# A change to a kernel

A Trainium2 kernel in raw Bass. Each change is traced through the code before it is run; then its result is given, and at the end why.

## The inputs

From the reference program:

~~~python
kernel_name = 'mk_flamingo_gated_d1_seqx_r4_56dd21'
~~~

The reference program's inputs, by name, type and shape:

~~~text
x: float32 [4, 512, 256]
ctx_768: float32 [4, 1601, 192]
g_xattn: float32 [1]
g_ffn: float32 [1]
L0_xattn_Wq: float32 [256, 256]
L0_xattn_bq: float32 [256]
L0_xattn_Wk: float32 [192, 256]
L0_xattn_bk: float32 [256]
L0_xattn_Wv: float32 [192, 256]
L0_xattn_bv: float32 [256]
L0_xattn_W1: float32 [256, 512]
L0_xattn_b1: float32 [512]
L0_xattn_W2: float32 [512, 256]
L0_xattn_b2: float32 [256]
L0_ffn_Wg_s: float32 [512, 256]
L0_ffn_Wu_s: float32 [512, 256]
L0_ffn_Wd_s: float32 [256, 512]
L0_ffn_Wg: float32 [8, 512, 256]
L0_ffn_Wu: float32 [8, 512, 256]
L0_ffn_Wd: float32 [8, 256, 512]
L0_ffn_Wr: float32 [8, 256]
L0_ffn_rb: float32 [8]
~~~

## The kernel

This version passes the check below. Parts that the changes do not touch are left out, as marked.

~~~python
from contextlib import ExitStack
import numpy as np
import concourse.bass as bass
from concourse import mybir
ALU = mybir.AluOpType
ACT = mybir.ActivationFunctionType
AX = mybir.AxisListType
F32 = mybir.dt.float32
F32R = mybir.dt.float32r
I32 = mybir.dt.int32
U32 = mybir.dt.uint32
P = 128
B, N, D = 4, 512, 256
M, C = 1601, 192
H, HD = 16, 16
F1 = 512
E = 8
# ... lines 18 to 20 left out
NT = N // P
TT = B * NT
MT = (M + P - 1) // P
MP = 1604
KCH = MP // 4
VJOBS = (MT + 1) // 2
SCH = 402
UNITS = B * H // 4
# ... lines 29 to 31 left out
NBLK = (TOP * B * N - E) // P + E
NXB = 4
NYG = 4
EARLY = 10
GATHER_ORDER = list(range(EARLY, TT)) + list(range(EARLY))
LAST = slice(TT - NT, TT)
AT_LOGITS, AT_RANKS = 1, 2
STK = 3 * HD
# ... lines 40 to 48 stand in the diff
        return i
    return i - NBLK if i >= EARLY + NBLK else None
def key_rows(mt):
    return min(P, M - mt * P)
def schedule():
    def scores(u):
        return [("S", u, p, t, q) for p in range(2) for t in range(NT) for q in range(4)]
    def x_jobs(b):
        return [("XT", b, dt) for dt in range(2)], [("Q", b, dt) for dt in range(2)]
# ... lines 58 to 61 left out
    chunks = [[] for _ in range(UNITS * MT)]
    early = scores(0)
    for u in range(1, UNITS):
        start = MT * (u - 1) - LEAD
        for n, chunk in enumerate(scores(u)):
            at = start + n * MT // len(scores(u))
            if at < 0:
                early.append(chunk)
            else:
                chunks[at].append(chunk)
    others = [[] for _ in range(UNITS * MT)]
    for u in range(UNITS):
        b, hg = divmod(u, 4)
        at = {mt: others[MT * u + mt] for mt in range(MT)}
        if u > 0:
            at[2].append(("SUM", u - 1))
            at[4].append(("DIV", u - 1))
        if u + 1 < UNITS:
            at[MT - LEAD].append(("MX", u + 1))
        if hg == 0 and b > 0:
            for f, mt in enumerate((7, 8, 9, 11)):
                at[mt].append(("W1", b - 1, f))
            at[12].append(("W2", b - 1, 0))
        if hg == 1 and b > 0:
            at[0].append(("W2", b - 1, 1))
        if hg == 1 and b + 1 < B:
            xt, q = x_jobs(b + 1)
            for mt, job in zip((1, 3, 5, 6, 7, 8, 9, 11, 12), xt + q + k_jobs(b + 1)):
                at[mt].append(job)
        if hg == 2 and b + 1 < B:
            for mt, job in zip((0, 1, 3, 5, 6, 7, 8, 9, 11, 12), k_jobs(b + 1)[5:] + v_jobs(b + 1)):
                at[mt].append(job)
        if u == UNITS - 1:
            for n in range(B - 1):
                for mt, job in zip((3 * n + 5, 3 * n + 6, 3 * n + 7), (("XT2", n, 0), ("XT2", n, 1), ("LG", n))):
                    at[min(mt, MT - 1)].append(job)
    xt, q = x_jobs(0)
    first = k_jobs(0) + xt + q + v_jobs(0)
    b = B - 1
    last = ([("SUM", UNITS - 1), ("DIV", UNITS - 1)] + [("W1", b, f) for f in range(F1 // P)] +
            [("W2", b, 0), ("W2", b, 1)])
    return first, early, [(m // MT, m % MT, chunks[m], others[m]) for m in range(UNITS * MT)], last
def build(nc, I, O):
    with ExitStack() as whole:
        def kept(name, shape):
            return whole.enter_context(nc.sbuf_tensor(name, shape, F32))
        x1 = kept("x1", [P, TT, D])
        stats, mv = kept("stats", [P, TT, 6]), kept("mv", [P, TT, 2])
        veps, power, rstd = kept("veps", [P, TT]), kept("power", [P, TT]), kept("rstd", [P, TT])
        tg = kept("tg", [P, 2])
        ident = kept("ident", [P, P])
        xg_dram = nc.dram_tensor("sorted_x", (NBLK * P, D), F32).ap()
        yg_dram = nc.dram_tensor("sorted_y", (NBLK * P, D), F32).ap()
        parts = kept("parts", [P, 4 * (N + MP)])
        cold = kept("cold", [P, 2 * MP])
        xn2 = parts[:, 0:TT * D].rearrange("p (t d) -> p t d", d=D)
        xn2T = parts[:, TT * D:2 * TT * D].rearrange("p (k n) -> p k n", k=2)
        wgu_s = cold[:, 0:4 * F2].rearrange("p (k n) -> p k n", k=2)
        wd_s = cold[:, 4 * F2:4 * F2 + FK * D].rearrange("p (k n) -> p k n", k=FK)
        wr, rb = kept("wr", [P, 2, E]), kept("rb", [P, E])
        logit = kept("logit", [P, TT, E])
        shared = (xn2, xn2T, wgu_s, wd_s, wr, rb, logit)
        attention(nc, I, x1, stats, mv, veps, power, rstd, tg, ident, xg_dram, parts, cold, shared)
        experts(nc, I, O, x1, stats, mv, veps, power, rstd, tg, ident, xg_dram, yg_dram, shared)
def load_expert(sp, I, e, gu, down, done):
    for k in range(2):
        rows = slice(k * P, (k + 1) * P)
        sp.dma_start(gu[:, k, 0:F2], I["WgT"][e, rows, :]).then_inc(done, 16)
        sp.dma_start(gu[:, k, F2:2 * F2], I["WuT"][e, rows, :]).then_inc(done, 16)
    sp.dma_start(down, I["WdT"][e].rearrange("(k p) n -> p k n", p=P)).then_inc(done, 16)
def rstd_on_pool(nc, pool, tiles, mv, veps, rstd, power, ready, at, done, before):
    n = tiles.stop - tiles.start
    pool.wait_ge(ready, at)
    nc.gpsimd.tensor_scalar(veps[:, tiles], mv[:, tiles, 1], EPS, None, ALU.add).then_inc(done, 1)
    pool.wait_ge(done, before + 1)
    nc.gpsimd.tensor_tensor(rstd[:, tiles], veps[:, tiles], power[:, 0:n], ALU.pow).then_inc(done, 1)
def attention(nc, I, x1, stats, mv, veps, power, rstd, tg, ident, xg_dram,
              parts, cold, shared):
    xn2, xn2T, wgu_s, wd_s, wr, rb, logit = shared
# ... lines 141 to 162 stand in the diff
        def sb(name, shape, dt=F32):
# ... lines 164 to 171 stand in the diff
        wq = sb("wq", [P, 2, D])
        wk0, wk1 = sb("wk0", [P, D]), sb("wk1", [P, D])
        wv0, wv1 = sb("wv0", [P, D]), sb("wv1", [P, D])
        bq, bk, b1 = sb("bq", [P, 2]), sb("bk", [P, 2]), sb("b1", [P, F1 // P])
        b2 = sb("b2", [P, D])
        w1 = sb("w1", [P, 2, F1])
        w2 = sb("w2", [P, F1 // P, D])
        c0, c1 = cold[:, 0:MP], cold[:, MP:2 * MP]
        xn = sb("xn", [P, NT, D])
# ... lines 181 to 183 left out
        vp = sb("vp", [P, 2, MT, H, VW])
        kst = [sb(f"kst{i}", [P, 2, MP], F32R) for i in range(NKB)]
        qst = [sb(f"qst{i}", [P, 2, N], F32R) for i in range(NKB)]
        zeros = sb("zeros", [P, D])
        mpart = sb("mpart", [P, 4, NT, 4])
        mx = sb("mx", [P, 4, NT])
        mneg = sb("mneg", [16, P], F32R)
        probs = sb("probs", [P, NPB, 4, N])
        osb = sb("osb", [P, N])
        rden = sb("rden", [P, NT, 4])
        rspread = sb("rspread", [P, NT, 4, 32])
# ... lines 195 to 201 stand in the diff
        padded = sem("padded")
        packed = [sem("packed0"), sem("packed1")]
        pool_ready = sem("pool_ready")
        var_ready, rstd_ready = sem("var_ready"), sem("rstd_ready")
        tanh_done = sem("tanh_done")
        spread_ready = sem("spread_ready")
        hi_ready = sem("hi_ready")
        xn_ready = sem("xn_ready")
        s_full, s_free = sem("s_full"), sem("s_free")
        job_full, free_act, free_dve = sem("job_full"), sem("free_act"), sem("free_dve")
        dve_part = sem("dve_part")
        stack_loaded = [[sem(f"stack_loaded{i}_{p}") for p in range(2)] for i in range(NKB)]
        row_loaded = [sem(f"row_loaded{i}") for i in range(NKB)]
        mx_ready = sem("mx_ready")
# ... lines 216 to 222 stand in the diff
        block = ctx.enter_context(nc.Block())
        @block.sync
        def _(sp):
            def load_x(b):
                sp.dma_start(x1[:, b * NT:(b + 1) * NT, :],
                             I["x"][b].rearrange("(t p) d -> p t d", p=P)).then_inc(x_loaded[b], 16)
            def load_ctx(b):
                if b > 0:
                    sp.wait_ge(job_full, count(("V", b - 1, VJOBS - 1)))
                for dst, r0, r1 in ((c0, 0, P), (c1, P, C)):
# ... lines 233 to 235 left out
            for b in range(B):
                load_x(b)
            def pack(u):
                sp.wait_ge(free_dve, freed["DIV", u])
                b, hg = divmod(u, 4)
                if hg == 0 and b > 0:
                    sp.wait_ge(job_full, count(("W1", b - 1, F1 // P - 1)))
                for h in range(4):
                    at = 64 * (hg % 2) + HD * h
                    sp.dma_start(onc[at:at + HD, hg // 2, :], on[32 * h:32 * h + HD, u % 2, :]).then_inc(packed[u % 2], 16)
            def load_stacks(u):
                b, hg = divmod(u, 4)
                sp.wait_ge(free_dve, max(freed["K", b, 1, 3], freed["Q", b, 1]))
                if u >= NKB:
                    sp.wait_ge(st_full, 4 * MT * (u - NKB + 1))
                for p in range(2):
                    loaded = stack_loaded[u % NKB][p]
                    for j in range(2):
                        head = 4 * hg + 2 * p + j
                        dt, r = head // 8, HD * (head % 8)
                        both, third = slice(64 * j, 64 * j + 2 * HD), slice(64 * j + 2 * HD, 64 * j + STK)
                        sp.dma_start(kst[u % NKB][both, p, :].bitcast(F32),
                                     kc[r:r + HD, dt].bitcast(F32)).then_inc(loaded, 16)
                        sp.dma_start(qst[u % NKB][both, p, :].bitcast(F32),
                                     qc[r:r + HD, dt, 0:1, :].to_broadcast([HD, 2, N]).bitcast(F32)).then_inc(loaded, 16)
                        sp.dma_start(kst[u % NKB][third, p, :].bitcast(F32),
                                     kc[r:r + HD, dt, 0, :].bitcast(F32)).then_inc(loaded, 16)
                        sp.dma_start(qst[u % NKB][third, p, :].bitcast(F32),
                                     qc[r:r + HD, dt, 1, :].bitcast(F32)).then_inc(loaded, 16)
# ... lines 265 to 271 stand in the diff
            sp.dma_start(xg_dram.rearrange("(j p) d -> p j d", p=P),
                         zeros[:, None, :].to_broadcast([P, NBLK, D])).then_inc(zeroed, 16)
            load_stacks(0)
            load_stacks(1)
            load_rows(0)
            load_ctx(1)
            for u in range(UNITS):
                b, hg = divmod(u, 4)
                if u + 2 < UNITS:
# ... lines 281 to 283 left out
                if u + 1 < UNITS:
                    load_rows(u + 1)
                if hg == 2 and b + 2 < B:
                    load_ctx(b + 2)
                if u == UNITS - 2:
                    sp.wait_ge(job_full, count(("V", B - 1, VJOBS - 1)))
                    load_expert(sp, I, E, wgu_s, wd_s, ws_loaded)
            pack(UNITS - 1)
# ... lines 292 to 294 left out
        def _(pool):
            nc.gpsimd.memset(power[:], -0.5)
            nc.gpsimd.memset(ident[:], 0.0).then_inc(pool_ready, 1)
            nc.gpsimd.memset(sel[:], 0.0).then_inc(pool_ready, 1)
            pool.wait_ge(pool_ready, 2)
            nc.gpsimd.affine_select(out=ident[:], in_=ident[:], compare_op=ALU.not_equal, fill=1.0, base=0,
                                    pattern=[[-1, P]], channel_multiplier=1).then_inc(pool_ready, 1)
            nc.gpsimd.affine_select(out=sel[:], in_=sel[:], compare_op=ALU.not_equal, fill=1.0, base=-HD,
                                    pattern=[[-32, 4]], channel_multiplier=1).then_inc(pool_ready, 1)
# ... lines 304 to 325 stand in the diff
                             (bk[:], I["bk"]),
                             (wq[:], I["Wq"].rearrange("(k p) n -> p k n", p=P)),
                             (bq[:], I["bq"])):
                act.dma_start(dst, src).then_inc(qk_loaded, 16)
            act.wait_ge(padded, 2)
            for dst, src in ((wv0[:], I["Wv"][0:P, :]), (wv1[0:C - P, :], I["Wv"][P:C, :]),
                             (wv1[C - P:C - P + 1, :], I["bv"].partition_broadcast(1)),
                             (w1[:], I["W1"].rearrange("(k p) n -> p k n", p=P)),
                             (w2[:], I["W2"].rearrange("(k p) n -> p k n", p=P)),
                             (b1[:], I["b1"]),
                             (b2[:], I["b2"].partition_broadcast(P)),
# ... lines 337 to 340 left out
                act.dma_start(dst, src).then_inc(w_loaded, 16)
            act.wait_ge(qk_loaded, 16 * QK_LOADS)
            def take_pv(u):
                act.wait_ge(pv_done, MT * (u + 1))
                if u > 0:
                    act.wait_ge(free_dve, freed["DIV", u - 1])
# ... lines 347 to 353 stand in the diff
                        u = 4 * b - 1
                        for loaded in stack_loaded[u % NKB]:
                            act.wait_ge(loaded, STACK_LOADS * (u // NKB + 1))
                    act.wait_ge(job_full, count(job))
                    nc.scalar.activation(qc[:, dt, 0, :], slot, ACT.Identity, bias=bq[:, dt:dt + 1]
                                         ).then_inc(hi_ready, 1)
                elif kind == "K":
                    _, b, dt, q = job
                    act.wait_ge(job_full, count(job))
                    nc.scalar.activation(kc[:, dt, 0, q * KCH:(q + 1) * KCH], slot[:, 0:KCH], ACT.Identity,
                                         bias=bk[:, dt:dt + 1]).then_inc(hi_ready, 1)
                elif kind == "XT":
                    if b > 0:
                        act.wait_ge(job_full, count(("Q", b - 1, 1)))
                    act.wait_ge(job_full, count(job))
                    nc.scalar.activation(xnT[:, job[2], :], slot, ACT.Copy).then_inc(free_act, 1)
                elif kind == "V":
                    _, b, g = job
# ... lines 372 to 375 left out
                    act.wait_ge(job_full, count(job))
                    nc.scalar.activation(vp[0:w, b % 2, 2 * g:2 * g + mts, :, 0:HD],
                                         slot[0:w, 0:mts * D].rearrange("p (m h d) -> p m h d", h=H, d=HD), ACT.Copy
                                         ).then_inc(free_act, 1)
                elif kind == "W1":
                    f = job[2]
                    if b > 0:
                        act.wait_ge(job_full, count(("W2", b - 1, 1)))
                    act.wait_ge(job_full, count(job))
                    nc.scalar.activation(h1[:, f, :], slot, ACT.Relu, bias=b1[:, f:f + 1]).then_inc(free_act, 1)
            for job in first:
                take(job)
            act.wait_ge(w_loaded, 16 * W_LOADS)
            nc.scalar.activation(tg[:], gates[:], ACT.Tanh).then_inc(tanh_done, 1)
            for u, mt, _, jobs in steps:
                w, m = key_rows(mt), MT * u + mt
                for h in range(4):
# ... lines 393 to 399 stand in the diff
                            take(job)
                if mt == 0 and u > 0:
                    take_pv(u - 1)
            take_pv(UNITS - 1)
            for job in last_jobs:
# ... lines 405 to 420 stand in the diff
                    pe.wait_ge(xn_ready, NT * (b + 1))
                    for t in range(NT):
                        last = nc.tensor.transpose(slot[:, t * P:(t + 1) * P], xn[:, t, dt * P:(dt + 1) * P], ident[:])
                elif kind == "Q":
                    _, b, dt = job
                    pe.wait_ge(free_act, freed["XT", b, 1])
                    for k in range(2):
                        last = nc.tensor.matmul(slot, wq[:, k, dt * P:(dt + 1) * P], xnT[:, k, :],
                                                start=(k == 0), stop=(k == 1))
                elif kind == "K":
                    _, b, dt, q = job
                    pe.wait_ge(ctx_loaded, 64 * (b + 1))
                    for k, (w, c) in enumerate(((wk0, c0), (wk1, c1))):
                        last = nc.tensor.matmul(slot[:, 0:KCH], w[:, dt * P:(dt + 1) * P],
                                                c[:, q * KCH:(q + 1) * KCH], start=(k == 0), stop=(k == 1))
                elif kind == "V":
                    _, b, g = job
                    if (b, g) == (0, 0):
                        pe.wait_ge(w_loaded, 16 * W_LOADS)
                    for mt in range(2 * g, min(2 * g + 2, MT)):
                        w, i = key_rows(mt), mt % 2
                        for k, (c, wv) in enumerate(((c0, wv0), (c1, wv1))):
                            last = nc.tensor.matmul(slot[0:w, i * D:(i + 1) * D], c[:, mt * P:mt * P + w], wv[:, :],
                                                    start=(k == 0), stop=(k == 1))
                elif kind == "MX":
                    pe.wait_ge(mx_ready, job[1] + 1)
                    last = nc.tensor.transpose(slot[0:16, 0:P], mx[:].rearrange("p h t -> p (h t)"), ident[:])
                elif kind == "SUM":
                    pe.wait_ge(pv_free, job[1] + 2)
                    for t in range(NT):
                        last = nc.tensor.matmul(slot[:, 4 * t:4 * t + 4], osb[:, t * P:(t + 1) * P],
                                                sel[:], start=True, stop=True)
                elif kind == "DIV":
                    pe.wait_ge(spread_ready, job[1] + 1)
                    for t in range(NT):
                        last = nc.tensor.matmul(slot[:, t * P:(t + 1) * P],
                                                rspread[:, t].rearrange("p h j -> p (h j)"),
                                                ident[:], start=True, stop=True)
                elif kind == "XT2":
                    _, b, k = job
                    pe.wait_ge(xn2_ready, NT * (b + 1))
                    for t in range(NT):
                        last = nc.tensor.transpose(slot[:, t * P:(t + 1) * P],
                                                   xn2[:, b * NT + t, k * P:(k + 1) * P], ident[:])
                elif kind == "LG":
                    b = job[1]
                    pe.wait_ge(free_dve, freed["XT2", b, 1])
                    for t in range(NT):
                        at = (b * NT + t) * P
                        for k in range(2):
                            last = nc.tensor.matmul(slot[:, t * E:(t + 1) * E], xn2T[:, k, at:at + P],
                                                    wr[:, k, :], start=(k == 0), stop=(k == 1))
                elif kind == "W1":
                    _, b, f = job
                    for half in range(2):
                        pe.wait_ge(packed[half], 64 * 2 * (b + 1))
                    for k in range(2):
                        last = nc.tensor.matmul(slot, w1[:, k, f * P:(f + 1) * P], onc[:, k, :],
                                                start=(k == 0), stop=(k == 1))
                elif kind == "W2":
                    _, b, half = job
                    pe.wait_ge(free_act, freed["W1", b, F1 // P - 1])
                    for i in range(2):
                        t = 2 * half + i
                        for k in range(F1 // P):
                            last = nc.tensor.matmul(slot[:, i * D:(i + 1) * D], h1[:, k, t * P:(t + 1) * P],
                                                    w2[:, k, :], start=(k == 0), stop=(k == F1 // P - 1))
                last.then_inc(job_full, 1)
            def score(pair):
                _, u, p, t, q = pair
# ... lines 491 to 501 stand in the diff
                w, idx = key_rows(mt), 4 * (MT * u + mt) + h
                if mt == 0 and h == 0:
# ... lines 504 to 511 stand in the diff
                b, hg = divmod(u, 4)
                w = key_rows(mt)
                pe.wait_ge(exp_done, 4 * (m + 1))
# ... lines 515 to 522 stand in the diff
            pe.wait_ge(padded, 3)
            pe.wait_ge(qk_loaded, 16 * QK_LOADS)
            for job in first:
                do(job)
            for pair in early[:2 * 16]:
                score(pair)
            do(("MX", 0))
            for pair in early[2 * 16:]:
                score(pair)
            pe.wait_ge(free_dve, freed["MX", 0])
            pe.wait_ge(free_act, freed["V", 0, VJOBS - 1])
            for u, mt, chunk, jobs in steps:
                for pair in chunk[0:1]:
# ... lines 536 to 547 stand in the diff
            for job in last_jobs:
                do(job)
        @block.vector
        def _(dve):
            parts = [0]
            def own(ins):
                parts[0] += 1
                ins.then_inc(dve_part, 1)
                dve.wait_ge(dve_part, parts[0])
            nc.vector.memset(wk1[64:P, :], 0.0).then_inc(padded, 1)
            nc.vector.memset(wv1[64:P, :], 0.0).then_inc(padded, 1)
            nc.vector.memset(c1[64:P, :], 1.0).then_inc(padded, 1)
            nc.vector.memset(pv_ps[:], 0.0).then_inc(pv_free, 1)
            def statistics(b):
                dve.wait_ge(x_loaded[b], 16)
                for i in range(b * NT, (b + 1) * NT):
                    last = nc.vector.bn_stats(stats[:, i, :], x1[:, i, :])
                own(last)
                for i in range(b * NT, (b + 1) * NT):
                    last = nc.vector.bn_aggr(mv[:, i, :], stats[:, i, :])
# ... lines 568 to 597 stand in the diff
                    dve.wait_ge(mx_ready, u)
# ... lines 599 to 605 stand in the diff
                    if u >= 1:
# ... lines 607 to 613 stand in the diff
                dve.wait_ge(job_full, count(job))
                if kind == "LG":
                    at = job[1] * NT
                    nc.vector.tensor_tensor(logit[:, at:at + NT], slot[:, 0:NT * E].rearrange("p (t e) -> p t e", e=E),
                                            rb[:, None, :].to_broadcast([P, NT, E]), ALU.add
                                            ).then_inc(free_dve, 1)
                elif kind == "XT2":
                    _, b, k = job
                    nc.vector.tensor_copy(xn2T[:, k, b * N:(b + 1) * N], slot).then_inc(free_dve, 1)
                elif kind == "Q":
                    _, b, dt = job
                    dve.wait_ge(hi_ready, hi_count[job])
                    nc.vector.scalar_tensor_tensor(out=qc[:, dt, 1, :], in0=slot, scalar=bq[:, dt:dt + 1],
                                                   in1=qc[:, dt, 0, :].bitcast(F32), op0=ALU.add, op1=ALU.subtract
                                                   ).then_inc(free_dve, 1)
                elif kind == "K":
                    _, b, dt, q = job
                    cols = slice(q * KCH, (q + 1) * KCH)
                    dve.wait_ge(hi_ready, hi_count[job])
                    nc.vector.scalar_tensor_tensor(out=kc[:, dt, 1, cols], in0=slot[:, 0:KCH], scalar=bk[:, dt:dt + 1],
                                                   in1=kc[:, dt, 0, cols].bitcast(F32), op0=ALU.add, op1=ALU.subtract
                                                   ).then_inc(free_dve, 1)
                elif kind == "MX":
                    u = job[1]
                    if u >= 1:
                        dve.wait_ge(row_loaded[(u - 1) % NKB], 64 * ((u - 1) // NKB + 1))
                    nc.vector.tensor_scalar(mneg[:], slot[0:16, 0:P], -1.0, None, ALU.mult).then_inc(free_dve, 1)
                elif kind == "SUM":
                    nc.vector.reciprocal(rden[:].rearrange("p t h -> p (t h)"), slot[:, 0:16]).then_inc(free_dve, 1)
                elif kind == "DIV":
                    u = job[1]
                    if u >= 2:
                        dve.wait_ge(packed[u % 2], 64 * (u // 2))
# ... lines 647 to 668 stand in the diff
            for pair in early[2 * 16:]:
# ... lines 670 to 685 stand in the diff
    xn2, xn2T, wgu_s, wd_s, wr, rb, logit = shared
    with ExitStack() as ctx:
        def sb(name, shape, dt=F32):
            return ctx.enter_context(nc.sbuf_tensor(name, shape, dt))
        def sem(name):
            return ctx.enter_context(nc.semaphore(name))
        gu_ps = ctx.enter_context(nc.psum_tensor("gu_ps", [P, 2, 2, 512], F32))
        ht_ps = ctx.enter_context(nc.psum_tensor("ht_ps", [P, 2, 512], F32))
        y_ps = ctx.enter_context(nc.psum_tensor("y_ps", [P, 512], F32))
        t_ps = ctx.enter_context(nc.psum_tensor("t_ps", [P, 512], F32))
        acc = sb("acc", [P, TT, D])
        wgu = sb("wgu", [P, E, 2, 2 * F2])
        wd = sb("wd", [P, E, FK, D])
# ... lines 699 to 719 left out
        xb, xbT = sb("xb", [P, NXB, D]), sb("xbT", [P, 2, 2, P])
        ysb = sb("ysb", [P, NXB, D])
        yg = sb("y_back", [P, NYG, 2, D])
# ... lines 723 to 726 left out
        xn2_ready, turned, xn2T_ready = sem("xn2_ready"), sem("turned"), sem("xn2T_ready")
# ... lines 728 to 740 left out
        block = ctx.enter_context(nc.Block())
        @block.sync
        def _(sp):
# ... lines 744 to 757 left out
            for n, t in enumerate(GATHER_ORDER[TT - EARLY:]):
                sp.wait_ge(combined, TT - EARLY + n + 1)
                sp.dma_start(O["out"][t // NT, (t % NT) * P:(t % NT + 1) * P, :], x1[:, t, :]).then_inc(out_done, 16)
            for n, t in enumerate(range(EARLY, TT)):
                sp.wait_ge(y_out, EARLY + NBLK + n + 1)
                sp.dma_start(O["out"][t // NT, (t % NT) * P:(t % NT + 1) * P, :], x1[:, t, :]).then_inc(out_done, 16)
            sp.wait_ge(out_done, 16 * TT)
        @block.gpsimd
        def _(pool):
# ... lines 767 to 772 left out
            rstd_on_pool(nc, pool, LAST, mv, veps, rstd, power, ln, 1, sq, 0)
            pool.wait_ge(xn2_ready, NT)
            pool.wait_ge(slots_ready, 1)
            for t in range(TT):
                for c in range(2):
                    pool.indirect_dma_start(xg_dram[:], bass.IndirectOffsetOnAxis(ap=slot_i[:, c, t:t + 1], axis=0),
                                            xn2[:, t, :], None).then_inc(scattered, 16)
            for i in range(NXB):
                pool.wait_ge(y_stored[i], 16 * ((NBLK - 1 - i) // NXB + 1))
            for n, t in enumerate(GATHER_ORDER):
# ... lines 783 to 789 left out
        def _(act):
# ... lines 791 to 801 left out
            for i in range(JOBS + 1):
# ... lines 803 to 806 left out
                if i == AT_LOGITS:
                    act.wait_ge(logits_ready, 1)
                    nc.scalar.activation(prob[:], logit[:], ACT.Exp, scale=-1.0).then_inc(exp_ready, 1)
        @block.tensor
        def _(pe):
            owners = {}
            def turn_last():
                pe.wait_ge(xn2_ready, NT)
                for k, bank in enumerate((t_ps, y_ps)):
                    for t in range(NT):
                        last = nc.tensor.transpose(bank[:, t * P:(t + 1) * P],
                                                   xn2[:, LAST.start + t, k * P:(k + 1) * P], ident[:])
# ... lines 819 to 826 left out
            def ranks():
# ... lines 828 to 830 left out
                at, n = TT * E, TT * E
                nc.tensor.matmul(t_ps[:, at:at + n], lower[:], flat, start=True, stop=True)
                nc.tensor.matmul(t_ps[:, at + n:at + 2 * n], ones[:], flat, start=True, stop=True
# ... lines 834 to 841 left out
            def gate_up(i):
# ... lines 843 to 849 left out
                if tile_of(i) is None:
                    pe.wait_ge(xt_ready, r + 1)
                    owners[r] = pe.value_load(owner[0:1, r:r + 1], min_val=0, max_val=E - 1)
                for f in range(2):
                    for k in range(2):
                        if tile_of(i) is not None:
# ... lines 856 to 869 left out
            def down(i):
# ... lines 871 to 874 left out
                for k in range(FK):
                    w = wd_s[:, k, :] if tile_of(i) is not None else wd[:, bass.ds(owners[r], 1), k, :]
                    last = nc.tensor.matmul(y_ps[:, 0:D], hT[:, i % 2, k, :], w, start=(k == 0), stop=(k == FK - 1))
# ... lines 878 to 894 left out
        def _(dve):
            own_steps = [0]
            def own(ins):
                own_steps[0] += 1
                ins.then_inc(step, 1)
                dve.wait_ge(step, own_steps[0])
            last_tiles = range(LAST.start, LAST.stop)
            for t in last_tiles:
                last = nc.vector.bn_stats(stats[:, t, :], x1[:, t, :])
# ... lines 904 to 908 left out
            for t in last_tiles:
                nc.vector.tensor_scalar(xn2[:, t, :], x1[:, t, :], mv[:, t, 0:1], rstd[:, t:t + 1],
                                        ALU.subtract, ALU.mult).then_inc(xn2_ready, 1)
# ... lines 912 to 916 left out
            def take_last():
                dve.wait_ge(turned, 1)
                for k, bank in enumerate((t_ps, y_ps)):
                    nc.vector.tensor_copy(xn2T[:, k, LAST.start * P:LAST.stop * P], bank[:]).then_inc(xn2T_ready, 1)
            def route():
                dve.wait_ge(logits_full, 1)
                nc.vector.tensor_tensor(logit[:, LAST], t_ps[:, LAST.start * E:LAST.stop * E].rearrange(
                                            "p (t e) -> p t e", e=E), rb[:, None, :].to_broadcast([P, NT, E]),
                                        ALU.add).then_inc(logits_ready, 1)
# ... lines 926 to 939 left out
                nc.vector.tensor_tensor(cnt[:], hot[:, 0], hot[:, 1], ALU.add).then_inc(cnt_ready, 1)
# ... lines 941 to 968 left out
            def hidden(i):
# ... lines 970 to 972 left out
                nc.vector.tensor_tensor(h_sb[:, i % 2, :], s_sb[:, i % 2, :], gu_ps[:, i % 2, 1, :],
                                        ALU.mult).then_inc(h_ready, 1)
# ... lines 975 to 979 left out
            def take_y(i):
                dve.wait_ge(y_full, i + 1)
                r, t = i - EARLY, tile_of(i)
                if t is not None and t >= EARLY:
                    dve.wait_ge(combined, GATHER_ORDER.index(t) + 1)
                    nc.vector.scalar_tensor_tensor(out=x1[:, t, :], in0=y_ps[:, 0:D], scalar=tg[:, 1:2],
                                                   in1=x1[:, t, :], op0=ALU.mult, op1=ALU.add).then_inc(y_out, 1)
# ... lines 987 to 993 left out
                nc.vector.tensor_copy(dst, y_ps[:, 0:D]).then_inc(y_out, 1)
            def combine(n):
# ... lines 996 to 1004 left out
                nc.vector.scalar_tensor_tensor(out=x1[:, t, :], in0=acc[:, t, :], scalar=tg[:, 1:2],
                                               in1=x1[:, t, :], op0=ALU.mult, op1=ALU.add).then_inc(combined, 1)
            late = JOBS - (TT - EARLY) + 2
            for i in range(JOBS + 2):
# ... lines 1009 to 1018 left out
                if i >= late:
                    steps = TT - EARLY
# ... lines 1021 to 1060 left out
~~~

## The check

Each version is built for the chip and then run in the instruction-level simulator with its race detector on. The run must end, and the outputs must be finite and agree with the reference within bounds. A version can fail by a data race, a semaphore race, a deadlock, NaN or inf, wrong values, a read of memory that it has not written, or a refusal by the build. The simulator fills memory that was never written with NaN and refuses most reads of bytes that still belong to an earlier tile. The race detector takes semaphore waits and drains, with what follows from them, as order. Queue order serves between TensorE's matmuls and transposes, except in the row-tile case below; on another engine it does not order a compute instruction's write after an earlier compute instruction's read, whatever the distance. It also counts as data races, when nothing orders them, two engines on one PSUM bank and 32-partition quadrant, reads included; two matmuls from different row tiles of one tiling mode into one bank and quadrant; and two Pool instructions in which different Q7 cores both read or both write the same 16 partitions, the cores being counted from each operand's start partition. A wait on an engine's compute instruction covers its earlier compute instructions. Most reads of SBUF or PSUM bytes last written under another tensor's name are refused, padding included.

## Change 1, to the kernel above

~~~diff
--- before.py
+++ after.py
@@ -40,9 +40,9 @@
 NKB = 3
 NPB = 2
 LEAD = 3
-NS = 3
-NW = 4
+NR = 4
 NST = 3
+ROWS = 64
 VW = HD + 1
 def tile_of(i):
     if i < EARLY:
@@ -141,22 +141,25 @@
     first, early, steps, last_jobs = schedule()
     order = first + [("MX", 0)] + [job for _, _, _, jobs in steps for job in jobs] + last_jobs
     place = {job: n for n, job in enumerate(order)}
-    inner = range(len(first) + 1, len(order) - len(last_jobs))
-    def bank(n):
-        return 0 if n in inner else n % NW
-    before_in_bank = {}
-    held = {}
-    for n in range(len(order)):
-        if bank(n) in held:
-            before_in_bank[n] = order[held[bank(n)]]
-        held[bank(n)] = n
+    pairs = early + [pair for _, _, chunk, _ in steps for pair in chunk]
+    pair_at = {pair: n for n, pair in enumerate(pairs)}
+    def halves(some):
+        return [(pair, j) for pair in some for j in range(2)]
+    ring = first + halves(early[:2 * 16]) + [("MX", 0)] + halves(early[2 * 16:])
+    for _, _, chunk, jobs in steps:
+        ring += halves(chunk[0:2]) + jobs + halves(chunk[2:])
+    ring += last_jobs
+    ring_at = {user: n for n, user in enumerate(ring)}
+    def bank(user):
+        return ring_at[user] % NR
+    def bank_owner(user):
+        n = ring_at[user]
+        return ring[n - NR] if n >= NR else None
     by_act = [job for job in order if job[0] in ("XT", "V", "W1")]
     by_dve = [job for job in order if job[0] not in ("XT", "V", "W1")]
     leading = [job for job in order if job[0] in ("Q", "K")]
     freed = {job: n + 1 for jobs in (by_act, by_dve) for n, job in enumerate(jobs)}
     hi_count = {job: n + 1 for n, job in enumerate(leading)}
-    pairs = early + [pair for _, _, chunk, _ in steps for pair in chunk]
-    pair_at = {pair: n for n, pair in enumerate(pairs)}
     def count(job):
         return place[job] + 1
     with ExitStack() as ctx:
@@ -164,8 +167,8 @@
             return ctx.enter_context(nc.sbuf_tensor(name, shape, dt))
         def sem(name):
             return ctx.enter_context(nc.semaphore(name))
-        s_ps = ctx.enter_context(nc.psum_tensor("s_ps", [P, NS, 512], F32))
-        work = ctx.enter_context(nc.psum_tensor("work", [P, NW, 512], F32))
+        ring_ps = ctx.enter_context(nc.psum_tensor("ring_ps", [P, NR, 512], F32))
+        st_ps = ctx.enter_context(nc.psum_tensor("st_ps", [P, NST, 512], F32))
         pv_ps = ctx.enter_context(nc.psum_tensor("pv_ps", [P, 512], F32))
         gates = sb("gates", [P, 2])
         sel = sb("sel", [P, 4])
@@ -195,7 +198,7 @@
         on = sb("on", [P, 2, N])
         onc = sb("onc", [P, 2, N])
         h1 = sb("h1", [P, F1 // P, N])
-        ytmp = sb("ytmp", [P, NT, D])
+        gb2 = sb("gb2", [P, D])
         x_loaded, w_loaded = [sem(f"x_loaded{b}") for b in range(B)], sem("w_loaded")
         qk_loaded = sem("qk_loaded")
         ctx_loaded = sem("ctx_loaded")
@@ -216,7 +219,9 @@
         st_full, exp_done, pv_done, pv_free = sem("st_full"), sem("exp_done"), sem("pv_done"), sem("pv_free")
         xn2_ready = sem("xn2_ready")
         ws_loaded = sem("ws_loaded")
-        x1_ready = sem("x1_ready")
+        stats2_ready = sem("stats2_ready")
+        biased = sem("biased")
+        gated = sem("gated")
         zeroed = sem("zeroed")
         QK_LOADS, W_LOADS = 5, 11
         STACK_LOADS = 16 * 2 * 4
@@ -265,7 +270,7 @@
             def load_rows(u):
                 sp.wait_ge(free_dve, freed["MX", u])
                 for h in range(4):
-                    at = 64 * (h % 2) + STK
+                    at = 64 * (h % 2) + ROWS - 1
                     sp.dma_start(qst[u % NKB][at:at + 1, h // 2, :].rearrange("o (t n) -> o t n", n=P).bitcast(F32),
                                  mneg[NT * h:NT * (h + 1), :].bitcast(F32)).then_inc(row_loaded[u % NKB], 16)
             sp.wait_ge(pool_ready, 5)
@@ -304,22 +309,53 @@
             nc.gpsimd.memset(zeros[:], 0.0)
             nc.gpsimd.memset(vp[:, :, :, :, HD:VW].rearrange("p c m h o -> p (c m h) o"), 1.0)
             for i in range(NKB):
-                last = nc.gpsimd.memset(kst[i][:].bitcast(F32), 1.0)
+                nc.gpsimd.memset(kst[i][:].bitcast(F32), 1.0)
+                last = nc.gpsimd.memset(qst[i][:].bitcast(F32), 0.0)
             last.then_inc(pool_ready, 1)
             def make_rstd(b):
                 rstd_on_pool(nc, pool, slice(b * NT, (b + 1) * NT), mv, veps, rstd, power, var_ready, b + 1,
                              rstd_ready, 2 * b)
-            make_rstd(0)
-            make_rstd(1)
+            def normalise(b):
+                pool.wait_ge(rstd_ready, 2 * (b + 1))
+                pool.wait_ge(job_full, count(("XT", b - 1, 1)))
+                for t in range(NT):
+                    i = b * NT + t
+                    nc.gpsimd.tensor_scalar(xn[:, t, :], x1[:, i, :], mv[:, i, 0:1], rstd[:, i:i + 1],
+                                            ALU.subtract, ALU.mult).then_inc(xn_ready, 1)
+            def add_bias(b):
+                pool.wait_ge(xn_ready, NT * (b + 1))
+                pool.wait_ge(var_ready, b + 1)
+                for i in range(b * NT, (b + 1) * NT):
+                    nc.gpsimd.tensor_tensor(x1[:, i, :], x1[:, i, :], gb2[:], ALU.add).then_inc(biased, 1)
+            def second_norm(b):
+                tiles = range(b * NT, (b + 1) * NT)
+                rstd_on_pool(nc, pool, slice(b * NT, (b + 1) * NT), mv, veps, rstd, power, var_ready, B + b + 1,
+                             rstd_ready, 2 * (B + b))
+                pool.wait_ge(rstd_ready, 2 * (B + b + 1))
+                for t in tiles:
+                    nc.gpsimd.tensor_scalar(xn2[:, t, :], x1[:, t, :], mv[:, t, 0:1], rstd[:, t:t + 1],
+                                            ALU.subtract, ALU.mult).then_inc(xn2_ready, 1)
+            for b in range(B):
+                make_rstd(b)
+            pool.wait_ge(tanh_done, 1)
+            pool.wait_ge(w_loaded, 16 * W_LOADS)
+            nc.gpsimd.tensor_scalar(gb2[:], b2[:], tg[:, 0:1], None, ALU.mult).then_inc(gated, 1)
+            pool.wait_ge(gated, 1)
+            add_bias(0)
             for u in range(UNITS):
-                if u % 4 == 1 and u // 4 + 2 < B:
-                    make_rstd(u // 4 + 2)
-                if u == UNITS - 1:
-                    rstd_on_pool(nc, pool, slice(0, TT - NT), mv, veps, rstd, power, var_ready, B + 1,
-                                 rstd_ready, 2 * B)
+                b, hg = divmod(u, 4)
                 pool.wait_ge(free_dve, freed["SUM", u])
                 nc.gpsimd.tensor_copy(rspread[:], rden[:, :, :, None].to_broadcast([P, NT, 4, 32])
                                       ).then_inc(spread_ready, 1)
+                if hg == 0 and b + 1 < B:
+                    normalise(b + 1)
+                    add_bias(b + 1)
+                if u == UNITS - 2:
+                    for v in range(UNITS - NKB, UNITS):
+                        for loaded in stack_loaded[v % NKB]:
+                            pool.wait_ge(loaded, STACK_LOADS * (v // NKB + 1))
+                    for b in range(B - 1):
+                        second_norm(b)
         @block.scalar
         def _(act):
             for dst, src in ((wk0[:], I["Wk"][0:P, :]), (wk1[0:C - P, :], I["Wk"][P:C, :]),
@@ -347,7 +383,7 @@
                 nc.scalar.activation(osb[:], pv_ps[:], ACT.Copy).then_inc(pv_free, 1)
             def take(job):
                 kind, b = job[0], job[1]
-                slot = work[:, bank(place[job])]
+                slot = ring_ps[:, bank(job)]
                 if kind == "Q":
                     dt = job[2]
                     if dt == 0 and b > 0:
@@ -393,7 +429,7 @@
                     act.wait_ge(st_full, 4 * m + h + 1)
                     if h == 0 and m >= NPB:
                         act.wait_ge(pv_done, m - NPB + 1)
-                    nc.scalar.activation(probs[0:w, m % NPB, h, :], work[0:w, 1 + (4 * m + h) % NST, :], ACT.Exp,
+                    nc.scalar.activation(probs[0:w, m % NPB, h, :], st_ps[0:w, (4 * m + h) % NST, :], ACT.Exp,
                                          scale=SCALE).then_inc(exp_done, 1)
                     if h == 1:
                         for job in jobs:
@@ -405,16 +441,18 @@
                 take(job)
         @block.tensor
         def _(pe):
-            def free_bank(job):
-                if job in by_act:
-                    pe.wait_ge(free_act, freed[job])
+            def free_bank(user):
+                if user is None:
+                    return
+                if user[0] in pair_at:
+                    pe.wait_ge(s_free, 2 * pair_at[user[0]] + user[1] + 1)
+                elif user in by_act:
+                    pe.wait_ge(free_act, freed[user])
                 else:
-                    pe.wait_ge(free_dve, freed[job])
+                    pe.wait_ge(free_dve, freed[user])
             def do(job):
-                n = place[job]
-                slot = work[:, bank(n)]
-                if n in before_in_bank:
-                    free_bank(before_in_bank[n])
+                slot = ring_ps[:, bank(job)]
+                free_bank(bank_owner(job))
                 kind = job[0]
                 if kind == "XT":
                     _, b, dt = job
@@ -491,11 +529,9 @@
                 if (t, q) == (0, 0):
                     pe.wait_ge(stack_loaded[u % NKB][p], STACK_LOADS * (u // NKB + 1))
                 for j in range(2):
-                    n = 2 * pair_at[pair] + j
-                    rows = slice(64 * j, 64 * j + STK)
-                    if n >= NS:
-                        pe.wait_ge(s_free, n - NS + 1)
-                    nc.tensor.matmul(s_ps[:, n % NS, 0:SCH], qst[u % NKB][rows, p, t * P:(t + 1) * P],
+                    rows = slice(64 * j, 64 * j + ROWS - 1)
+                    free_bank(bank_owner((pair, j)))
+                    nc.tensor.matmul(ring_ps[:, bank((pair, j)), 0:SCH], qst[u % NKB][rows, p, t * P:(t + 1) * P],
                                      kst[u % NKB][rows, p, score_at(q):score_at(q) + SCH],
                                      start=True, stop=True).then_inc(s_full, 1)
             def st(u, mt, h):
@@ -504,8 +540,8 @@
                     pe.wait_ge(row_loaded[u % NKB], 64 * (u // NKB + 1))
                 if idx >= NST:
                     pe.wait_ge(exp_done, idx - NST + 1)
-                rows = slice(64 * (h % 2), 64 * (h % 2) + STK + 1)
-                nc.tensor.matmul(work[0:w, 1 + idx % NST, :], kst[u % NKB][rows, h // 2, mt * P:mt * P + w],
+                rows = slice(64 * (h % 2), 64 * (h % 2) + ROWS)
+                nc.tensor.matmul(st_ps[0:w, idx % NST, :], kst[u % NKB][rows, h // 2, mt * P:mt * P + w],
                                  qst[u % NKB][rows, h // 2, :], start=True, stop=True).then_inc(st_full, 1)
             def pv(m):
                 u, mt = divmod(m, MT)
@@ -515,8 +551,11 @@
                 if mt == 0:
                     pe.wait_ge(free_act, freed["V", b, VJOBS - 1])
                     pe.wait_ge(pv_free, u + 1)
+                values = vp[0:w, b % 2, mt].rearrange("p h o -> p (h o)")
                 for h in range(4):
-                    last = nc.tensor.matmul(pv_ps[32 * h:32 * h + VW, :], vp[0:w, b % 2, mt, 4 * hg + h, :],
+                    c0 = VW * (4 * hg + h)
+                    c1 = min(c0 + 32, VW * H)
+                    last = nc.tensor.matmul(pv_ps[32 * h:32 * h + c1 - c0, :], values[:, c0:c1],
                                             probs[0:w, m % NPB, h, :], start=(mt == 0), stop=(mt == MT - 1))
                 last.then_inc(pv_done, 1)
             pe.wait_ge(pool_ready, 4)
@@ -536,12 +575,14 @@
                     score(pair)
                 for h in range(2):
                     st(u, mt, h)
+                for pair in chunk[1:2]:
+                    score(pair)
                 for job in jobs:
                     do(job)
-                for pair in chunk[1:]:
-                    score(pair)
                 for h in range(2, 4):
                     st(u, mt, h)
+                for pair in chunk[2:]:
+                    score(pair)
                 if MT * u + mt > 0:
                     pv(MT * u + mt - 1)
             pv(MT * UNITS - 1)
@@ -568,30 +609,21 @@
                 last.then_inc(var_ready, 1)
             statistics(0)
             dve.wait_ge(qk_loaded, 16 * QK_LOADS)
-            def normalise(b):
-                dve.wait_ge(rstd_ready, 2 * b + 2)
-                if b > 0:
-                    dve.wait_ge(job_full, count(("XT", b - 1, 1)))
+            def normalise():
+                dve.wait_ge(rstd_ready, 2)
                 for t in range(NT):
-                    i = b * NT + t
-                    nc.vector.tensor_scalar(xn[:, t, :], x1[:, i, :], mv[:, i, 0:1], rstd[:, i:i + 1],
+                    nc.vector.tensor_scalar(xn[:, t, :], x1[:, t, :], mv[:, t, 0:1], rstd[:, t:t + 1],
                                             ALU.subtract, ALU.mult).then_inc(xn_ready, 1)
-            def second_norm():
-                tiles = range(TT - NT)
-                dve.wait_ge(x1_ready, TT - NT)
-                for i in tiles:
-                    last = nc.vector.bn_stats(stats[:, i, :], x1[:, i, :])
-                own(last)
-                for i in tiles:
-                    last = nc.vector.bn_aggr(mv[:, i, :], stats[:, i, :])
-                last.then_inc(var_ready, 1)
-                for u in range(UNITS - NKB, UNITS):
-                    for loaded in stack_loaded[u % NKB]:
-                        dve.wait_ge(loaded, STACK_LOADS * (u // NKB + 1))
-                dve.wait_ge(rstd_ready, 2 * B + 2)
-                for t in tiles:
-                    nc.vector.tensor_scalar(xn2[:, t, :], x1[:, t, :], mv[:, t, 0:1], rstd[:, t:t + 1],
-                                            ALU.subtract, ALU.mult).then_inc(xn2_ready, 1)
+            def second_statistics(b, mt):
+                i = b * NT + mt - 1
+                if 1 <= mt <= NT:
+                    dve.wait_ge(free_dve, freed["W2", b, 1])
+                    nc.vector.bn_stats(stats[:, i, :], x1[:, i, :]).then_inc(stats2_ready, 1)
+                if mt == NT + 1:
+                    dve.wait_ge(stats2_ready, NT * (b + 1))
+                    for t in range(b * NT, (b + 1) * NT):
+                        last = nc.vector.bn_aggr(mv[:, t, :], stats[:, t, :])
+                    last.then_inc(var_ready, 1)
             def top_of(pair):
                 _, u, p, t, q = pair
                 if (p, t, q) == (0, 0, 0) and u >= 1:
@@ -599,7 +631,7 @@
                 for j in range(2):
                     n = 2 * pair_at[pair] + j
                     dve.wait_ge(s_full, n + 1)
-                    nc.vector.tensor_reduce(mpart[:, 2 * p + j, t, q:q + 1], s_ps[:, n % NS, 0:SCH], AX.X, ALU.max
+                    nc.vector.tensor_reduce(mpart[:, 2 * p + j, t, q:q + 1], ring_ps[:, bank((pair, j)), 0:SCH], AX.X, ALU.max
                                             ).then_inc(s_free, 1)
                 if (p, t, q) == (1, NT - 1, 3):
                     dve.wait_ge(s_free, n + 1)
@@ -607,7 +639,7 @@
                         dve.wait_ge(job_full, count(("MX", u - 1)))
                     nc.vector.tensor_reduce(mx[:], mpart[:], AX.X, ALU.max).then_inc(mx_ready, 1)
             def do(job):
-                slot = work[:, bank(place[job])]
+                slot = ring_ps[:, bank(job)]
                 kind = job[0]
                 if kind in ("XT", "V", "W1"):
                     return
@@ -647,22 +679,19 @@
                     nc.vector.tensor_tensor(on[:, u % 2, :], osb[:], slot, ALU.mult).then_inc(free_dve, 1)
                 elif kind == "W2":
                     _, b, half = job
-                    for i in range(2):
-                        last = nc.vector.tensor_tensor(ytmp[:, 2 * half + i, :], slot[:, i * D:(i + 1) * D], b2[:],
-                                                       ALU.add)
-                    last.then_inc(free_dve, 1)
-                    dve.wait_ge(free_dve, freed[job])
-                    dve.wait_ge(tanh_done, 1)
-                    for t in range(2 * half, 2 * half + 2):
-                        i = b * NT + t
-                        nc.vector.scalar_tensor_tensor(out=x1[:, i, :], in0=ytmp[:, t, :], scalar=tg[:, 0:1],
-                                                       in1=x1[:, i, :], op0=ALU.mult, op1=ALU.add
-                                                       ).then_inc(x1_ready, 1)
+                    dve.wait_ge(biased, NT * (b + 1))
+                    at = b * NT + 2 * half
+                    nc.vector.scalar_tensor_tensor(out=x1[:, at:at + 2, :].rearrange("p t d -> p (t d)"), in0=slot,
+                                                   scalar=tg[:, 0:1],
+                                                   in1=x1[:, at:at + 2, :].rearrange("p t d -> p (t d)"),
+                                                   op0=ALU.mult, op1=ALU.add).then_inc(free_dve, 1)
             for job in first:
                 if job == ("XT", 0, 0):
-                    normalise(0)
+                    normalise()
                     statistics(1)
                 do(job)
+            statistics(2)
+            statistics(3)
             for pair in early[:2 * 16]:
                 top_of(pair)
             do(("MX", 0))
@@ -670,16 +699,14 @@
                 top_of(pair)
             for u, mt, chunk, jobs in steps:
                 b, hg = divmod(u, 4)
-                for pair in chunk:
+                for pair in chunk[0:2]:
                     top_of(pair)
                 for job in jobs:
                     do(job)
-                if hg == 1 and mt == 0 and b + 1 < B:
-                    normalise(b + 1)
-                    if b + 2 < B:
-                        statistics(b + 2)
-                if u == UNITS - 1 and mt == 2:
-                    second_norm()
+                for pair in chunk[2:]:
+                    top_of(pair)
+                if hg == 3 and b > 0:
+                    second_statistics(b - 1, mt)
             for job in last_jobs:
                 do(job)
 def experts(nc, I, O, x1, stats, mv, veps, power, rstd, tg, ident, xg_dram, yg_dram, shared):
~~~

### Trace

1. The hunks in order.
- Constants: NS and NW go, NR=4 and ROWS=64 come.
- Job order: `ring`, `bank` and `bank_owner` replace `place`-based banks.
- PSUM: `ring_ps` (4 banks) and `st_ps` (3) replace `s_ps` and `work`.
- SBUF: `gb2` replaces `ytmp`.
- Semaphores: `stats2_ready`, `biased` and `gated` replace `x1_ready`.
- `load_rows`: the max row moves to partition 63 of each half.
- Pool: memset of `qst`; `normalise(b)` for b≥1, `add_bias` and `second_norm` move here.
- ACT: slots renamed.
- PE: `free_bank` by ring owner, 63-row scores, 64-row st, 32-column pv, new order of scores around jobs.
- DVE: `normalise` for b=0 only, all statistics early, `second_statistics` spread over steps, W2 fused into one instruction, chunks split in two.

2. Are the PSUM banks within space? 4 + 3 + 1 = 8 banks of 2 KiB, exactly the 8 that exist. In SBUF, `ytmp` held NT*D*4 = 4096 bytes per partition and `gb2` holds 1024, so usage falls by 3072.

3. Does the ring order match the engines? PE issues `chunk[0:1]`, two st, `chunk[1:2]`, jobs, two st, `chunk[2:]`. The ring lists `halves(chunk[0:2]) + jobs + halves(chunk[2:])`, the same order once st (its own banks) is set aside. DVE takes `chunk[0:2]`, jobs, `chunk[2:]`. User n waits for user n-4: a score half on `s_free >= 2*pair_at+j+1`, a job on its `freed` count. Each DVE job still increments `free_dve` once, W2 included. Two score halves come from row tiles 0 and 64 but fall in neighbouring banks, and reuse goes through the wait.

4. Are all 63 or 64 rows defined? `kst` is set to 1.0 and `qst` to 0.0 before `pool_ready` reaches 5, and SP waits `pool_ready, 5` before the stacks. Rows 48..62 contribute 1*0. Score stops at row 62, and st adds row 63, where `qst` holds the negated maximum and `kst` holds 1. The values agree with the earlier layout.

5. The pv widening: c0 = 17*(4*hg+h). For head 14 the end is 238+32 = 270; for head 15, c1 = min(287, 272) = 272, which gives 17 columns. Rows 17..31 of a quadrant now hold other finite sums; `sel` selects row 16 of each quadrant, and `pack` copies only HD rows. Names c0 and c1 are local to `pv`, so the context buffers in `do` are untouched.

6. Is x1 safe while Pool adds the bias? `add_bias` waits `xn_ready, NT*(b+1)` (normalising reads are done) and `var_ready, b+1` (statistics reads are done). W2 waits `biased, NT*(b+1)` before its update, and the later `bn_stats` waits `freed["W2", b, 1]`. Rewriting `stats` and `mv` on DVE follows from `biased`, since Pool had waited on `var_ready` and had finished its own reads. These orders hold through semaphores.

7. Start of Pool: `make_rstd(0)` needs var_ready 1, and DVE then normalises b=0. `make_rstd(1..3)` need var_ready up to 4. DVE gives the second at XT(0,0) and the other two after the first jobs, with no wait on Pool's later work. `tanh_done` follows ACT's first jobs. `gated` then reaches 1 and `add_bias(0)` runs. Pool enters its unit loop.

8. Pool, trip u=0: it first meets `pool.wait_ge(free_dve, freed["SUM", u])`, that is SUM 0, then writes `rspread`, and only after that, with hg=0 and b+1=1, calls `normalise(1)`, which takes `xn_ready` from 4 to 8. When does PE issue SUM 0? The schedule has `if u > 0: at[2].append(("SUM", u - 1))`, so SUM 0 stands at unit 1, mt=2.

9. Where does PE need `xn_ready` 8? For u=1, hg=1 and b=0, `zip((1, 3, 5, ...), xt + q + k_jobs(b + 1))` puts XT(1,0) at unit 1, mt=1. PE's XT branch does `pe.wait_ge(xn_ready, NT * (b + 1))` = 8. That is one step before SUM 0 in the same PE queue.

10. Can anything else lift either semaphore? `xn_ready` gets 4 from DVE's `normalise()`, now limited to tiles 0..3, and further increments only from Pool's `normalise(b)`. The removed DVE lines `if hg == 1 and mt == 0 and b + 1 < B: normalise(b + 1)` used to supply 8 just before mt=1. `free_dve` reaches `freed["SUM", 0]` only by DVE's SUM 0 reciprocal, because the jobs before it in `by_dve` (the first Q and K jobs, MX 0, MX 1) give one less. DVE's SUM waits `job_full, count(("SUM",0))`, which PE issues after XT(1,0). XT counts in `by_act` and adds nothing to `free_dve`.

11. The cycle is closed: PE at XT(1,0) waits for Pool's `normalise(1)`; Pool waits for DVE's SUM 0; DVE waits for PE's SUM 0; PE cannot pass XT(1,0). The schedule function is not changed, and the left-out k_jobs/v_jobs lines cannot move the first two `xt` jobs ahead of their zip positions. No timing avoids this cycle.

12. The remaining places, briefly. `second_norm` runs after the spread of SUM 14, at unit 15 mt=2, and XT2 0 comes at mt=5; its third batch needs var_ready 7, which DVE gives at mt=5 before XT2 2 at mt=11. That part would be consistent if reached. The fused W2 has one PSUM input, which is legal on VectorE; the Trainium skill's PSUM page limits a VectorE instruction to one tensor input from there.

13. Weighing: no race or refusal was found in the work before unit 1. The certain fault is the wait cycle at unit 1, mt=1, so the forecast is that PE, DVE and Pool stop for ever and the run does not end.

Verdict before the run: it deadlocks (chance of passing: 3 in 100).

### Result

The version deadlocked.

~~~text
DeadlockException: Deadlock detected!
simulate(): machine quiescent with 37 timeline(s) still parked — deadlock:
  core 0 I-147: parked on SemWait { wait: SyncWait { sync_type: semaphore, id: 121, ant_name: Some("free_dve"), wait_mode: sem_ge_imm, wait_value: Some(14), wait_reg: None }, receive_overhead_ns: 0 }
  core 0 I-3417: parked on SemWait { wait: SyncWait { sync_type: semaphore, id: 116, ant_name: Some("xn_ready"), wait_mode: sem_ge_imm, wait_value: Some(8), wait_reg: None }, receive_overhead_ns: 29 }
  core 0 I-580: parked on SemWait { wait: SyncWait { sync_type: semaphore, id: 121, ant_name: Some("free_dve"), wait_mode: sem_ge_imm, wait_value: Some(13), wait_reg: None }, receive_overhead_ns: 35 }
[cut]
~~~

## Trying a fix

Steps 8 to 11 found it. `xn_ready` 8 is PE's wait at XT(1,0), `free_dve` 13 Pool's for SUM 0, counting a likely eight K jobs; 14 is likely SP's `pack(0)`, only a follower. The printout is cut. Pool must normalise before its SUM wait.

~~~diff
--- before.py
+++ after.py
@@ -345,10 +345,10 @@
             for u in range(UNITS):
                 b, hg = divmod(u, 4)
+                if hg == 0 and b + 1 < B:
+                    normalise(b + 1)
+                    add_bias(b + 1)
                 pool.wait_ge(free_dve, freed["SUM", u])
                 nc.gpsimd.tensor_copy(rspread[:], rden[:, :, :, None].to_broadcast([P, NT, 4, 32])
                                       ).then_inc(spread_ready, 1)
-                if hg == 0 and b + 1 < B:
-                    normalise(b + 1)
-                    add_bias(b + 1)
                 if u == UNITS - 2:
                     for v in range(UNITS - NKB, UNITS):
~~~

At u = 0, 4 and 8 Pool now needs only early statistics and the previous batch's XT, so `xn_ready` reaches 8, 12 and 16 before PE's XT waits. No count or space changes, and the SUM before each trip comes at unit 4b, ahead of XT at unit 4b+1. The risk is a second fault beyond unit 1, in the widened `pv`, the fused W2 or `second_norm`; their waits and counts look consistent, so passing is likely. Chance of passing: 84 in 100.

The patched version passed the check.

The run confirms that the reordered Pool trip ends the deadlock and that nothing hidden behind it fails this check; it was not run on a chip. The patch cures the fault and keeps the whole change. In Pool's queue the spreads of units 0, 4 and 8 now follow a batch of normalising and bias. "Pool now needs only early statistics" is false: at u = 0 it also passes the waits on `tanh_done`, `w_loaded` and `gated`. "The SUM before each trip" holds for u = 4 and 8 alone, since no wait on a SUM stands ahead of the trip at u = 0. The count of eight K jobs guessed at left-out lines, and said likely.

## Why change 1 failed

The deciding rule is in the code: a `wait_ge` can never pass when the increments it needs lie, through other queues, behind itself. Before the change DVE called `normalise(b + 1)` at hg 1, mt 0, ahead of XT at mt=1 and with no wait on the SUM of unit 4b. A chip would hang too, since each wait holds its queue and no other increment exists.

The trace in hindsight. The forecast of a deadlock was right, and steps 8 to 11 decided it. The failing run said little on the bias ordering of step 6, since Pool parked after `add_bias(0)` and before any W2, and nothing on the second norm of step 12, which it did not reach. The patched version moves only the calls of `normalise` and `add_bias` within the trip, leaves `second_norm` and the widened pv lines as they were, and passed, which agrees with both steps. Step 11's remark on the left-out `k_jobs` and `v_jobs` holds, because `zip` pairs mt=1 with the first `xt` job regardless of them.

To carry over. When work moves to another engine's queue, place its first consumer and every wait ahead of it in the issue order: here the Pool producer sat behind SUM 0 at mt=2 while its consumer XT(1,0) sat at mt=1.
